# A change to a kernel

A Trainium2 kernel in Tile for eight cores. Each change is traced through the code before it is run; then its result is given, and at the end why.

## The inputs

From the reference program:

~~~python
kernel_name = 'mk_adj_ffn_d2_adj_r2_7ddf5a'
~~~

The reference program's inputs, by name, type and shape, before any split over the cores:

~~~text
x: bfloat16 [3327, 256]
adj: bfloat16 [3327, 3327]
L0_gnn_weight: bfloat16 [256, 256]
L0_gnn_bias: bfloat16 [256]
L0_gnn_node_w: bfloat16 [256, 1]
L0_gnn_edge_w: bfloat16 [256, 256]
L0_ffn_Wg: bfloat16 [256, 8]
L0_ffn_bg: bfloat16 [8]
L0_ffn_W1: bfloat16 [8, 256, 512]
L0_ffn_W3: bfloat16 [8, 256, 512]
L0_ffn_W2: bfloat16 [8, 512, 256]
L1_gnn_W: bfloat16 [256, 256]
L1_gnn_b: bfloat16 [256]
L1_ffn_gate_w: bfloat16 [8, 256]
L1_ffn_w1: bfloat16 [8, 1024, 256]
L1_ffn_b1: bfloat16 [8, 1024]
L1_ffn_w2: bfloat16 [8, 256, 1024]
L1_ffn_b2: bfloat16 [8, 256]
~~~

## The kernel

This version passes the check below.

~~~python
import concourse.bass as bass
import concourse.tile as tile
from concourse import mybir
ALU = mybir.AluOpType
ACT = mybir.ActivationFunctionType
AX = mybir.AxisListType
BF = mybir.dt.bfloat16
F32 = mybir.dt.float32
N = 3327
T = 416
D = 256
R = 8
MT = [128, 128, 128, 32]
NEG = -9000000000000000.0
GROUPS = [list(range(8))]
def input_shard_spec():
    ax = ("core_a", "core_b", "hbm")
    return {
        "L1_ffn_w1": (ax, None, None),
        "L1_ffn_w2": (ax, None, None),
    }
def kernel(tc, ins, outs):
    nc = tc.nc
    out = outs[0]
    because = "rank index is below 8"
    sp_pid = nc.sync.partition_id()
    sp_start = nc.s_assert_within(nc.sync.snap(sp_pid * T), 0, 2912, skip_runtime_bounds_check_because=because)
    sp_last = nc.s_assert_within(nc.sync.snap(sp_pid * T + (T - 1) - sp_pid // 7), 415, N - 1, skip_runtime_bounds_check_because=because)
    ac_pid = nc.scalar.partition_id()
    ac_start = nc.s_assert_within(nc.scalar.snap(ac_pid * T), 0, 2912, skip_runtime_bounds_check_because=because)
    ac_last = nc.s_assert_within(nc.scalar.snap(ac_pid * T + (T - 1) - ac_pid // 7), 415, N - 1, skip_runtime_bounds_check_because=because)
    from contextlib import ExitStack
    with ExitStack() as st:
        cpool = st.enter_context(tc.sbuf_pool(name="const", bufs=1))
        wk = st.enter_context(tc.sbuf_pool(name="work", bufs=2))
        dram = st.enter_context(tc.tile_pool(name="dram", bufs=1, space=bass.MemoryType.DRAM))
        xb = cpool.tile([128, 4, D], BF, name="xb")
        nc.sync.dma_start(out=xb[:, 0:3, :], in_=ins["x"][bass.ds(sp_start, 384), :].rearrange("(g p) d -> p g d", p=128))
        nc.sync.dma_start(out=xb[:31, 3, :], in_=ins["x"][bass.ds(sp_start + 384, 31), :])
        nc.sync.dma_start(out=xb[31:32, 3, :], in_=ins["x"][bass.ds(sp_last, 1), :])
        ew = cpool.tile([128, 2, D], BF, name="ew")
        nc.scalar.dma_start(out=ew[:], in_=ins["L0_gnn_edge_w"][:].rearrange("(k p) c -> p k c", p=128))
        gw = cpool.tile([128, 2, D], BF, name="gw")
        nc.scalar.dma_start(out=gw[:], in_=ins["L0_gnn_weight"][:].rearrange("(k p) c -> p k c", p=128))
        nw = cpool.tile([128, D], BF, name="nw")
        nc.scalar.dma_start(out=nw[:], in_=ins["L0_gnn_node_w"][:].rearrange("d o -> (o d)").partition_broadcast(128))
        bias0 = cpool.tile([128, D], BF, name="bias0")
        nc.scalar.dma_start(out=bias0[:], in_=ins["L0_gnn_bias"][:].partition_broadcast(128))
        w1n = cpool.tile([128, 2, D], BF, name="w1n")
        nc.scalar.dma_start(out=w1n[:], in_=ins["L1_gnn_W"][:].rearrange("(k p) c -> p k c", p=128))
        bias1 = cpool.tile([128, D], BF, name="bias1")
        nc.scalar.dma_start(out=bias1[:], in_=ins["L1_gnn_b"][:].partition_broadcast(128))
        wg = cpool.tile([128, 2, 8], BF, name="wg")
        nc.scalar.dma_start(out=wg[:], in_=ins["L0_ffn_Wg"][:].rearrange("(k p) e -> p k e", p=128))
        bg = cpool.tile([128, 8], BF, name="bg")
        nc.scalar.dma_start(out=bg[:], in_=ins["L0_ffn_bg"][:].partition_broadcast(128))
        gwn = cpool.tile([8, D], BF, name="gwn")
        nc.scalar.dma_start(out=gwn[:], in_=ins["L1_ffn_gate_w"][:])
        b1n = cpool.tile([64, 128], BF, name="b1n")
        nc.scalar.dma_start(out=b1n[:], in_=ins["L1_ffn_b1"][:].rearrange("e (m p) -> (e m) p", p=128))
        b2n = cpool.tile([8, D], BF, name="b2n")
        nc.scalar.dma_start(out=b2n[:], in_=ins["L1_ffn_b2"][:])
        ident = cpool.tile([128, 128], BF, name="ident")
        nc.gpsimd.memset(ident[:], 1.0)
        nc.gpsimd.affine_select(ident[:], ident[:], pattern=[[-1, 128]], compare_op=ALU.is_equal, fill=0.0, base=0, channel_multiplier=1)
        identf = cpool.tile([128, 128], F32, name="identf")
        nc.gpsimd.memset(identf[:], 1.0)
        nc.gpsimd.affine_select(identf[:], identf[:], pattern=[[-1, 128]], compare_op=ALU.is_equal, fill=0.0, base=0, channel_multiplier=1)
        onesf = cpool.tile([128, 128], F32, name="onesf")
        nc.gpsimd.memset(onesf[:], 1.0)
        nhalf = cpool.tile([128, 4], F32, name="nhalf")
        nc.gpsimd.memset(nhalf[:], -0.5)
        x = cpool.tile([128, 4, D], F32, name="x")
        xn = cpool.tile([128, 4, D], BF, name="xn")
        xnT = cpool.tile([128, 2, T], BF, name="xnT")
        adjT = cpool.tile([128, 26, T], BF, name="adjT")
        w0 = cpool.tile([128, 8, 3072], BF, name="w0")
        adj_src = ins["adj"]
        def ln_stats(src):
            mv = wk.tile([128, 4, 2], F32, name="mv")
            nc.gpsimd.memset(mv[:], 1.0)
            for g in range(4):
                m = MT[g]
                s6 = wk.tile([128, 6], F32, name="s6")
                nc.vector.bn_stats(s6[:m, :], src[:m, g, :])
                nc.vector.bn_aggr(mv[:m, g, :], s6[:m, :])
            rstd = wk.tile([128, 4], F32, name="rstd")
            nc.vector.tensor_scalar_add(rstd[:], mv[:, :, 1], 1e-5)
            nc.gpsimd.tensor_tensor(rstd[:], rstd[:], nhalf[:], ALU.pow)
            return mv, rstd
        def ln_apply(dst, src, mv, rstd):
            for g in range(4):
                m = MT[g]
                nc.vector.tensor_scalar(dst[:m, g, :], src[:m, g, :], mv[:m, g, 0:1], rstd[:m, g:g + 1], ALU.subtract, ALU.mult)
        def transpose_x(psp):
            for k in range(2):
                pt = psp.tile([128, 512], BF, name="pt")
                for g in range(4):
                    m = MT[g]
                    nc.tensor.transpose(pt[:, g * 128:g * 128 + m], xn[:m, g, k * 128:(k + 1) * 128], ident[:m, :m])
                nc.vector.tensor_copy(xnT[:, k, :], pt[:, :T])
        with ExitStack() as s2:
            ap = s2.enter_context(tc.sbuf_pool(name="att", bufs=1))
            sp = s2.enter_context(tc.sbuf_pool(name="att2", bufs=2))
            psT = s2.enter_context(tc.psum_pool(name="psT", bufs=2))
            psS = s2.enter_context(tc.psum_pool(name="psS", bufs=4))
            psO = s2.enter_context(tc.psum_pool(name="psO", bufs=2))
            adj = ap.tile([128, 4, N + 1], BF, name="adj")
            nc.vector.memset(adj[:, :, N:N + 1], 0.0)
            for g in range(4):
                m = MT[g]
                eng, stt = (nc.sync, sp_start) if g % 2 == 0 else (nc.scalar, ac_start)
                if g == 3:
                    m = 31
                    eng.dma_start(out=adj[31:32, g, :N], in_=adj_src[bass.ds(ac_last, 1), :])
                eng.dma_start(out=adj[:m, g, :N], in_=adj_src[bass.ds(stt + g * 128, m), :])
            wn = sp.tile([128, 4096], BF, name="wn", tag="S")
            nc.sync.dma_start(out=wn[:, 0:2048].rearrange("p (m d) -> p m d", m=8), in_=ins["L1_ffn_w1"][:].rearrange("o (m p) d -> p (o m) d", p=128))
            nc.scalar.dma_start(out=wn[:, 2048:4096].rearrange("p (k h) -> p k h", k=2), in_=ins["L1_ffn_w2"][:].rearrange("o (k p) h -> p (o k) h", p=128))
            mv, rstd = ln_stats(xb)
            xnf = sp.tile([128, 4, D], F32, name="xnf", tag="P")
            ln_apply(xnf, xb, mv, rstd)
            for g in range(4):
                m = MT[g]
                nc.vector.tensor_copy(xn[:m, g, :], xnf[:m, g, :])
                nc.vector.tensor_tensor(x[:m, g, :], xb[:m, g, :], bias0[:m, :], ALU.add)
            nl = ap.tile([128, 4], F32, name="nl")
            nc.gpsimd.memset(nl[:], -1e30)
            for g in range(4):
                m = MT[g]
                junk = wk.tile([128, D], F32, name="junk", bufs=1)
                nc.vector.scalar_tensor_tensor(junk[:m, :], xnf[:m, g, :], 1.0, nw[:m, :], ALU.mult, ALU.mult, accum_out=nl[:m, g:g + 1])
            transpose_x(psT)
            snd = ap.tile([128, 1600], BF, name="snd")
            srem = ap.tile([32, D], BF, name="srem")
            for c in range(2):
                ps = psS.tile([128, 512], F32, name="ps")
                for k in range(2):
                    nc.tensor.matmul(ps[:, :T], ew[:, k, c * 128:(c + 1) * 128], xnT[:, k, :], start=(k == 0), stop=(k == 1))
                nc.scalar.copy(snd[:, c * T:(c + 1) * T], ps[:, :T])
            for g in range(4):
                m = MT[g]
                ps = psS.tile([128, 512], F32, name="ps")
                for k in range(2):
                    nc.tensor.matmul(ps[:m, :D], xnT[:, k, g * 128:g * 128 + m], gw[:, k, :], start=(k == 0), stop=(k == 1))
                if g < 3:
                    nc.scalar.copy(snd[:, 832 + g * D:832 + (g + 1) * D], ps[:, :D])
                else:
                    nc.scalar.copy(srem[:, :], ps[:32, :D])
            g1 = ap.tile([128, R, 1600], BF, name="g1")
            g1r = ap.tile([128, 2, D], BF, name="g1r")
            g1n = ap.tile([128, R, 4], F32, name="g1n")
            with tc.collective(replica_groups=GROUPS, shared_outs=[g1[:], g1r[:], g1n[:]], sems=1) as cc:
                (recv,) = cc.sems
                tot = 0
                tot += cc.remote_dma_broadcast_einops(g1n[:], nl[:], remote_sem=recv, repeat="R p f -> S p R f")
                tot += cc.remote_dma_broadcast_einops(g1[:], snd[:], remote_sem=recv, repeat="R p f -> S p R f")
                for h in range(2):
                    tot += cc.remote_dma_broadcast_einops(g1r[:, h, :], srem[16 * h:16 * h + 16, :], remote_sem=recv, repeat="R p f -> S (R p) f")
                cc.wait_inc(recv, tot, acquire=[g1[:], g1r[:], g1n[:]])
            for e in range(8):
                nc.vector.tensor_copy(w0[:, e, 0:1], g1r[:, 0, 0:1])
                nc.vector.tensor_copy(w0[:, e, 1024:1025], g1r[:, 0, 0:1])
                nc.vector.tensor_copy(w0[:, e, 2048:2049], g1r[:, 0, 0:1])
                eng = nc.sync if e % 2 == 0 else nc.scalar
                eng.dma_start(out=w0[:, e, 0:1024].rearrange("p (k h) -> p k h", k=2), in_=ins["L0_ffn_W1"][e].rearrange("(k p) h -> p k h", p=128))
                eng.dma_start(out=w0[:, e, 1024:2048].rearrange("p (k h) -> p k h", k=2), in_=ins["L0_ffn_W3"][e].rearrange("(k p) h -> p k h", p=128))
                eng.dma_start(out=w0[:, e, 2048:3072].rearrange("p (m d) -> p m d", m=4), in_=ins["L0_ffn_W2"][e].rearrange("(m p) d -> p m d", p=128))
            def rem_cols(eng, src_ap, m):
                t = wk.tile([128, 256], BF, name="remt", bufs=6)
                sv = src_ap.rearrange("p (r k) -> p r k", k=T)
                for h in range(2):
                    eng.tensor_copy(t[:m, h * 128:(h + 1) * 128].rearrange("p (r k) -> p r k", k=16), sv[:, :, 384 + 16 * h:400 + 16 * h])
                return t
            def tr_cols(dst, src_ap, m, j, rem):
                if j < 24:
                    r, g = divmod(j, 3)
                    c0 = T * r + g * 128
                    v = src_ap[:, c0:c0 + 128]
                else:
                    v = rem[:m, (j - 24) * 128:(j - 23) * 128]
                nc.tensor.transpose(dst, v, ident[:m, :m])
            arem = [rem_cols(nc.gpsimd, adj[:MT[g], g, :], MT[g]) for g in range(4)]
            for j in range(26):
                pt = psT.tile([128, 512], BF, name="pt")
                for g in range(4):
                    m = MT[g]
                    tr_cols(pt[:, g * 128:g * 128 + m], adj[:m, g, :], m, j, arem[g])
                nc.scalar.copy(adjT[:, j, :], pt[:, :T])
            for g in range(4):
                m = MT[g]
                nc.vector.tensor_scalar(adj[:m, g, :N], adj[:m, g, :N], 0.0, NEG, ALU.is_le, ALU.mult)
            wl = cpool.tile([128, 4096], BF, name="wl")
            for k in range(2):
                for q in range(2):
                    pt = psT.tile([128, 512], BF, name="pt")
                    for mm in range(4):
                        m = q * 4 + mm
                        nc.tensor.transpose(pt[:, mm * 128:(mm + 1) * 128], wn[:, m * 256 + k * 128:m * 256 + k * 128 + 128], ident[:])
                    nc.scalar.copy(wl[:, k * 1024 + q * 512:k * 1024 + (q + 1) * 512], pt[:])
            for q in range(4):
                pt = psT.tile([128, 512], BF, name="pt")
                for mm in range(2):
                    for k in range(2):
                        m = q * 2 + mm
                        nc.tensor.transpose(pt[:, (mm * 2 + k) * 128:(mm * 2 + k + 1) * 128], wn[:, 2048 + k * 1024 + m * 128:2048 + k * 1024 + m * 128 + 128], ident[:])
                nc.scalar.copy(wl[:, 2048 + q * 512:2048 + (q + 1) * 512], pt[:])
            na = ap.tile([128, 4], F32, name="na")
            nc.gpsimd.affine_select(g1n[:, 7, 3:4], g1n[:, 7, 3:4], pattern=[[0, 1]], compare_op=ALU.not_equal, fill=-1e30, base=-31, channel_multiplier=1)
            pm = wk.tile([128, 1], F32, name="pm")
            nc.vector.reduce_max(pm[:], g1n[:].rearrange("p r g -> p (r g)"), axis=AX.X)
            ps = psO.tile([128, 512], F32, name="po")
            nc.tensor.transpose(ps[:1, :128], pm[:], identf[:])
            gm = wk.tile([1, 1], F32, name="gm")
            nc.vector.reduce_max(gm[:], ps[:1, :128], axis=AX.X)
            ps = psO.tile([128, 512], F32, name="po")
            nc.tensor.matmul(ps[:, :1], onesf[:1, :], gm[:], start=True, stop=True)
            ngm = wk.tile([128, 1], F32, name="ngm")
            nc.vector.tensor_scalar_mul(ngm[:], ps[:, :1], -1.0)
            ex = wk.tile([128, 32], F32, name="ex")
            exs = wk.tile([128, 1], F32, name="exs")
            nc.scalar.activation(ex[:], g1n[:].rearrange("p r g -> p (r g)"), ACT.Exp, bias=ngm[:], accum_out=exs[:])
            ps = psO.tile([128, 512], F32, name="po")
            nc.tensor.matmul(ps[:, :1], onesf[:], exs[:], start=True, stop=True)
            rs = wk.tile([128, 1], F32, name="rs")
            nc.vector.reciprocal(rs[:], ps[:, :1])
            nc.scalar.activation(na[:], nl[:], ACT.Exp, bias=ngm[:])
            nc.vector.tensor_scalar(na[:], na[:], rs[:], None, ALU.mult)
            for g in range(4):
                m = MT[g]
                S = sp.tile([128, N], F32, name="S", tag="S")
                mx = wk.tile([128, R], F32, name="mx")
                for r in range(R):
                    c0 = T * r
                    n = T - 1 if r == 7 else T
                    ps = psS.tile([128, 512], F32, name="ps")
                    for c in range(2):
                        nc.tensor.matmul(ps[:m, :n], snd[:, c * T + g * 128:c * T + g * 128 + m], g1[:, r, c * T:c * T + n], start=(c == 0), stop=(c == 1))
                    nc.vector.tensor_tensor_reduce(S[:m, c0:c0 + n], ps[:m, :n], adj[:m, g, c0:c0 + n], 1.0, -3e38, ALU.add, ALU.max, mx[:m, r:r + 1])
                nm = wk.tile([128, 1], F32, name="nm")
                nc.vector.tensor_reduce(nm[:m], mx[:m, :], AX.X, ALU.max, negate=True)
                P = sp.tile([128, N + 1], BF, name="P", tag="P")
                nc.gpsimd.memset(P[:m, N:N + 1], 0.0)
                sm = wk.tile([128, 1], F32, name="sm")
                nc.scalar.activation(P[:m, :N], S[:m, :], ACT.Exp, bias=nm[:m], accum_out=sm[:m])
                prem = rem_cols(nc.vector, P[:m, :], m)
                AT = sp.tile([128, 26, 128], BF, name="AT", bufs=1)
                for q in range(7):
                    js = list(range(q * 4, min(26, q * 4 + 4)))
                    pt = psT.tile([128, 512], BF, name="pt")
                    ptv = pt[:].rearrange("p (j i) -> p j i", i=128)
                    for i, j in enumerate(js):
                        tr_cols(ptv[:, i, :m], P[:m, :], m, j, prem)
                    nc.vector.tensor_tensor(AT[:, js[0]:js[-1] + 1, :m], ptv[:, :len(js), :m], adjT[:, js[0]:js[-1] + 1, g * 128:g * 128 + m], ALU.mult)
                po = psO.tile([128, 512], F32, name="po")
                for j in range(26):
                    if j < 24:
                        r, gg = divmod(j, 3)
                        rhs = g1[:, r, 832 + gg * D:832 + (gg + 1) * D]
                    else:
                        rhs = g1r[:, j - 24, :]
                    nc.tensor.matmul(po[:m, :D], AT[:, j, :m], rhs, start=(j == 0), stop=(j == 25))
                sc = wk.tile([128, 1], F32, name="sc")
                nc.vector.reciprocal(sc[:m], sm[:m])
                nc.vector.tensor_tensor(sc[:m], sc[:m], na[:m, g:g + 1], ALU.mult)
                nc.vector.scalar_tensor_tensor(x[:m, g, :], po[:m, :D], sc[:m], x[:m, g, :], ALU.mult, ALU.add)
        fp = st.enter_context(tc.sbuf_pool(name="ffn", bufs=2))
        psT = st.enter_context(tc.psum_pool(name="psT2", bufs=2))
        psH = st.enter_context(tc.psum_pool(name="psH", bufs=4))
        psY = st.enter_context(tc.psum_pool(name="psY", bufs=2))
        w1p = st.enter_context(tc.sbuf_pool(name="w1p", bufs=1))
        wL = w1p.tile([128, R, 4096], BF, name="wL")
        with tc.collective(replica_groups=GROUPS, shared_outs=[wL[:]], sems=1) as cc:
            (recv,) = cc.sems
            tot = cc.remote_dma_broadcast_einops(wL[:], wl[:], remote_sem=recv, repeat="R p f -> S p R f")
            cc.wait_inc(recv, tot, acquire=[wL[:]])
        w1T = cpool.tile([128, 2, D], BF, name="w1T")
        for k in range(2):
            pt = psT.tile([128, 512], BF, name="pt")
            for k2 in range(2):
                nc.tensor.transpose(pt[:, k2 * 128:(k2 + 1) * 128], w1n[:, k2, k * 128:(k + 1) * 128], ident[:])
            nc.vector.tensor_copy(w1T[:, k, :], pt[:, :D])
        gT1 = cpool.tile([128, 2, 8], BF, name="gT1")
        pt = psT.tile([128, 512], BF, name="pt")
        for k in range(2):
            nc.tensor.transpose(pt[:, k * 8:(k + 1) * 8], gwn[:, k * 128:(k + 1) * 128], ident[:8, :8])
        nc.vector.tensor_copy(gT1[:].rearrange("p k e -> p (k e)"), pt[:, :16])
        b1T = cpool.tile([128, 64], F32, name="b1T")
        pt = psT.tile([128, 512], BF, name="pt")
        nc.tensor.transpose(pt[:, :64], b1n[:], ident[:64, :64])
        nc.vector.tensor_copy(b1T[:], pt[:, :64])
        def gates(wgt, bgt):
            gt = wk.tile([128, 4, 8], F32, name="gt")
            for g in range(4):
                m = MT[g]
                ps = psY.tile([128, 512], F32, name="py")
                for k in range(2):
                    nc.tensor.matmul(ps[:m, :8], xnT[:, k, g * 128:g * 128 + m], wgt[:, k, :], start=(k == 0), stop=(k == 1))
                lg = wk.tile([128, 8], F32, name="lg")
                if bgt is not None:
                    nc.vector.tensor_tensor(lg[:m], ps[:m, :8], bgt[:m, :], ALU.add)
                else:
                    nc.vector.tensor_copy(lg[:m], ps[:m, :8])
                t8 = wk.tile([128, 8], F32, name="t8")
                nc.vector.max(t8[:m], lg[:m])
                nb = wk.tile([128, 1], F32, name="nb")
                nc.vector.tensor_scalar(nb[:m], t8[:m, 0:1], t8[:m, 1:2], -0.5, ALU.add, ALU.mult)
                th = wk.tile([128, 8], F32, name="th")
                nc.scalar.activation(th[:m], lg[:m], ACT.Tanh, bias=nb[:m])
                nc.vector.tensor_scalar(th[:m], th[:m], 0.5, 0.5, ALU.mult, ALU.add)
                nc.vector.scalar_tensor_tensor(gt[:m, g, :], lg[:m], t8[:m, 1:2], th[:m], ALU.is_ge, ALU.mult)
            return gt
        mv, rstd = ln_stats(x)
        ln_apply(xn, x, mv, rstd)
        transpose_x(psT)
        gt = gates(wg, bg)
        for e in range(8):
            hT = fp.tile([128, 4, T], BF, name="hT")
            for m4 in range(4):
                pa = psH.tile([128, 512], F32, name="ph")
                pb = psH.tile([128, 512], F32, name="ph")
                for k in range(2):
                    nc.tensor.matmul(pa[:, :T], w0[:, e, k * 512 + m4 * 128:k * 512 + m4 * 128 + 128], xnT[:, k, :], start=(k == 0), stop=(k == 1))
                for k in range(2):
                    nc.tensor.matmul(pb[:, :T], w0[:, e, 1024 + k * 512 + m4 * 128:1024 + k * 512 + m4 * 128 + 128], xnT[:, k, :], start=(k == 0), stop=(k == 1))
                sl = fp.tile([128, T], F32, name="sl")
                nc.scalar.activation(sl[:], pa[:, :T], ACT.Silu)
                nc.vector.tensor_tensor(hT[:, m4, :], pb[:, :T], sl[:], ALU.mult)
            for g in range(4):
                m = MT[g]
                py = psY.tile([128, 512], F32, name="py")
                for m4 in range(4):
                    nc.tensor.matmul(py[:m, :D], hT[:, m4, g * 128:g * 128 + m], w0[:, e, 2048 + m4 * D:2048 + (m4 + 1) * D], start=(m4 == 0), stop=(m4 == 3))
                nc.vector.scalar_tensor_tensor(x[:m, g, :], py[:m, :D], gt[:m, g, e:e + 1], x[:m, g, :], ALU.mult, ALU.add)
        mv, rstd = ln_stats(x)
        ln_apply(xn, x, mv, rstd)
        g2 = w1p.tile([128, R, 3 * D], BF, name="g2")
        g2r = w1p.tile([128, 2, D], BF, name="g2r")
        with tc.collective(replica_groups=GROUPS, shared_outs=[g2[:], g2r[:]], sems=1) as cc:
            (recv,) = cc.sems
            tot = cc.remote_dma_broadcast_einops(g2[:], xn[:, 0:3, :].rearrange("p g d -> p (g d)"), remote_sem=recv, repeat="R p f -> S p R f")
            for h in range(2):
                tot += cc.remote_dma_broadcast_einops(g2r[:, h, :], xn[16 * h:16 * h + 16, 3, :], remote_sem=recv, repeat="R p f -> S (R p) f")
            cc.wait_inc(recv, tot, acquire=[g2[:], g2r[:]])
        aggT = cpool.tile([128, 2, T], BF, name="aggT")
        pz = [psH.tile([128, 512], F32, name="ph") for _ in range(2)]
        for j in range(26):
            for c in range(2):
                if j < 24:
                    r, gg = divmod(j, 3)
                    lh = g2[:, r, gg * D + c * 128:gg * D + c * 128 + 128]
                else:
                    lh = g2r[:, j - 24, c * 128:(c + 1) * 128]
                nc.tensor.matmul(pz[c][:, :T], lh, adjT[:, j, :], start=(j == 0), stop=(j == 25))
        for c in range(2):
            nc.scalar.copy(aggT[:, c, :], pz[c][:, :T])
        for g in range(4):
            m = MT[g]
            py = psY.tile([128, 512], F32, name="py")
            for c in range(2):
                nc.tensor.matmul(py[:m, :D], aggT[:, c, g * 128:g * 128 + m], w1T[:, c, :], start=(c == 0), stop=(c == 1))
            t = fp.tile([128, D], F32, name="t")
            nc.vector.tensor_tensor(t[:m], py[:m, :D], bias1[:m, :], ALU.add)
            nc.vector.scalar_tensor_tensor(x[:m, g, :], t[:m], 0.0, x[:m, g, :], ALU.max, ALU.add)
        mv, rstd = ln_stats(x)
        ln_apply(xn, x, mv, rstd)
        transpose_x(psT)
        gt = gates(gT1, None)
        gtb = wk.tile([128, 4, 8], BF, name="gtb")
        gTt = wk.tile([8, T], BF, name="gTt")
        pt = psT.tile([128, 512], BF, name="pt")
        for g in range(4):
            m = MT[g]
            nc.vector.tensor_copy(gtb[:m, g, :], gt[:m, g, :])
            nc.tensor.transpose(pt[:8, g * 128:g * 128 + m], gtb[:m, g, :], ident[:m, :m])
        nc.vector.tensor_copy(gTt[:], pt[:8, :T])
        for g in range(4):
            m = MT[g]
            py = psY.tile([128, 512], F32, name="py")
            nc.tensor.matmul(py[:m, :D], gTt[:, g * 128:g * 128 + m], b2n[:], start=True, stop=True)
            nc.vector.tensor_tensor(x[:m, g, :], py[:m, :D], x[:m, g, :], ALU.add)
        for e in range(8):
            hT = fp.tile([128, 8, T], BF, name="hT1")
            for m8 in range(8):
                pa = psH.tile([128, 512], F32, name="ph")
                for k in range(2):
                    nc.tensor.matmul(pa[:, :T], wL[:, e, k * 1024 + m8 * 128:k * 1024 + m8 * 128 + 128], xnT[:, k, :], start=(k == 0), stop=(k == 1))
                nc.scalar.activation(hT[:, m8, :], pa[:, :T], ACT.Gelu, bias=b1T[:, e * 8 + m8:e * 8 + m8 + 1])
            for g in range(4):
                m = MT[g]
                py = psY.tile([128, 512], F32, name="py")
                for m8 in range(8):
                    nc.tensor.matmul(py[:m, :D], hT[:, m8, g * 128:g * 128 + m], wL[:, e, 2048 + m8 * D:2048 + (m8 + 1) * D], start=(m8 == 0), stop=(m8 == 7))
                nc.vector.scalar_tensor_tensor(x[:m, g, :], py[:m, :D], gt[:m, g, e:e + 1], x[:m, g, :], ALU.mult, ALU.add)
        ob = cpool.tile([128, 4, D], BF, name="ob")
        for g in range(4):
            m = MT[g]
            nc.vector.tensor_copy(ob[:m, g, :], x[:m, g, :])
        od = dram.tile([R, T, D], BF, name="od")
        with tc.collective(replica_groups=GROUPS, shared_outs=[od[:]], sems=1) as cc:
            (recv,) = cc.sems
            tot = 0
            for g in range(4):
                m = MT[g]
                tot += cc.remote_dma_broadcast_einops(od[:, g * 128:g * 128 + m, :], ob[:m, g, :], remote_sem=recv, repeat="R p f -> S R p f")
            cc.wait_inc(recv, tot, acquire=[od[:]])
        nc.sync.dma_start(out=out[0:4 * T, :], in_=od[0:4].rearrange("r t d -> (r t) d"))
        nc.scalar.dma_start(out=out[4 * T:N, :], in_=od[4:8].rearrange("r t d -> (r t) d")[:N - 4 * T, :])
~~~

## The check

Each version is built for the chip and then run in the instruction-level simulator with its race detector on. The run must end, and the outputs must be finite and agree with the reference within bounds. A version can fail by a data race, a semaphore race, a deadlock, NaN or inf, wrong values, a read of memory that it has not written, or a refusal by the build. The simulator fills memory that was never written with NaN and refuses most reads of bytes that still belong to an earlier tile. Tile gives a tile its slot at its first write; tiles of one tag take their slots in the order in which the code first writes them, while other ready work may be reordered; a deadlock over slots is found when the kernel is built. The race detector takes semaphore waits and drains, with what follows from them, as order. Queue order serves between TensorE's matmuls and transposes, except in the row-tile case below; on another engine it does not order a compute instruction's write after an earlier compute instruction's read, whatever the distance. It also counts as data races, when nothing orders them, two engines on one PSUM bank and 32-partition quadrant, reads included; two matmuls from different row tiles of one tiling mode into one bank and quadrant; and two Pool instructions in which different Q7 cores both read or both write the same 16 partitions, the cores being counted from each operand's start partition. A wait on an engine's compute instruction covers its earlier compute instructions. Most reads of SBUF or PSUM bytes last written under another tensor's name are refused, padding included.

## Change 1, to the kernel above

~~~diff
--- before.py
+++ after.py
@@ -6,6 +6,9 @@
 AX = mybir.AxisListType
 BF = mybir.dt.bfloat16
 F32 = mybir.dt.float32
+F16 = mybir.dt.float16
+ET = mybir.EngineType
+NS = 896
 N = 3327
 T = 416
 D = 256
@@ -34,17 +37,19 @@
         cpool = st.enter_context(tc.sbuf_pool(name="const", bufs=1))
         wk = st.enter_context(tc.sbuf_pool(name="work", bufs=2))
         dram = st.enter_context(tc.tile_pool(name="dram", bufs=1, space=bass.MemoryType.DRAM))
-        xb = cpool.tile([128, 4, D], BF, name="xb")
+        s2 = ExitStack()
+        ap = s2.enter_context(tc.sbuf_pool(name="att", bufs=1))
+        xb = cpool.tile([128, 4, D], BF, name="xb", tag="xb")
         nc.sync.dma_start(out=xb[:, 0:3, :], in_=ins["x"][bass.ds(sp_start, 384), :].rearrange("(g p) d -> p g d", p=128))
         nc.sync.dma_start(out=xb[:31, 3, :], in_=ins["x"][bass.ds(sp_start + 384, 31), :])
         nc.sync.dma_start(out=xb[31:32, 3, :], in_=ins["x"][bass.ds(sp_last, 1), :])
-        ew = cpool.tile([128, 2, D], BF, name="ew")
+        ew = ap.tile([128, 2, D], BF, name="ew")
         nc.scalar.dma_start(out=ew[:], in_=ins["L0_gnn_edge_w"][:].rearrange("(k p) c -> p k c", p=128))
-        gw = cpool.tile([128, 2, D], BF, name="gw")
+        gw = ap.tile([128, 2, D], BF, name="gw")
         nc.scalar.dma_start(out=gw[:], in_=ins["L0_gnn_weight"][:].rearrange("(k p) c -> p k c", p=128))
-        nw = cpool.tile([128, D], BF, name="nw")
+        nw = ap.tile([128, D], BF, name="nw")
         nc.scalar.dma_start(out=nw[:], in_=ins["L0_gnn_node_w"][:].rearrange("d o -> (o d)").partition_broadcast(128))
-        bias0 = cpool.tile([128, D], BF, name="bias0")
+        bias0 = ap.tile([128, D], BF, name="bias0")
         nc.scalar.dma_start(out=bias0[:], in_=ins["L0_gnn_bias"][:].partition_broadcast(128))
         w1n = cpool.tile([128, 2, D], BF, name="w1n")
         nc.scalar.dma_start(out=w1n[:], in_=ins["L1_gnn_W"][:].rearrange("(k p) c -> p k c", p=128))
@@ -74,7 +79,7 @@
         xn = cpool.tile([128, 4, D], BF, name="xn")
         xnT = cpool.tile([128, 2, T], BF, name="xnT")
         adjT = cpool.tile([128, 26, T], BF, name="adjT")
-        w0 = cpool.tile([128, 8, 3072], BF, name="w0")
+        w0 = cpool.tile([128, 8, 3072], BF, name="w0", tag="w0")
         adj_src = ins["adj"]
         def ln_stats(src):
             mv = wk.tile([128, 4, 2], F32, name="mv")
@@ -99,8 +104,7 @@
                     m = MT[g]
                     nc.tensor.transpose(pt[:, g * 128:g * 128 + m], xn[:m, g, k * 128:(k + 1) * 128], ident[:m, :m])
                 nc.vector.tensor_copy(xnT[:, k, :], pt[:, :T])
-        with ExitStack() as s2:
-            ap = s2.enter_context(tc.sbuf_pool(name="att", bufs=1))
+        with s2:
             sp = s2.enter_context(tc.sbuf_pool(name="att2", bufs=2))
             psT = s2.enter_context(tc.psum_pool(name="psT", bufs=2))
             psS = s2.enter_context(tc.psum_pool(name="psS", bufs=4))
@@ -128,7 +132,7 @@
             nc.gpsimd.memset(nl[:], -1e30)
             for g in range(4):
                 m = MT[g]
-                junk = wk.tile([128, D], F32, name="junk", bufs=1)
+                junk = ap.tile([128, D], F32, name="junk")
                 nc.vector.scalar_tensor_tensor(junk[:m, :], xnf[:m, g, :], 1.0, nw[:m, :], ALU.mult, ALU.mult, accum_out=nl[:m, g:g + 1])
             transpose_x(psT)
             snd = ap.tile([128, 1600], BF, name="snd")
@@ -190,7 +194,7 @@
             for g in range(4):
                 m = MT[g]
                 nc.vector.tensor_scalar(adj[:m, g, :N], adj[:m, g, :N], 0.0, NEG, ALU.is_le, ALU.mult)
-            wl = cpool.tile([128, 4096], BF, name="wl")
+            wl = cpool.tile([128, 4096], BF, name="wl", tag="wl")
             for k in range(2):
                 for q in range(2):
                     pt = psT.tile([128, 512], BF, name="pt")
@@ -274,6 +278,22 @@
             (recv,) = cc.sems
             tot = cc.remote_dma_broadcast_einops(wL[:], wl[:], remote_sem=recv, repeat="R p f -> S p R f")
             cc.wait_inc(recv, tot, acquire=[wL[:]])
+        ohp = st.enter_context(tc.sbuf_pool(name="ohp", bufs=1))
+        ioti = ohp.tile([128, NS], mybir.dt.int32, name="ioti", tag="oh")
+        nc.gpsimd.iota(ioti[:], pattern=[[1, NS]], base=0, channel_multiplier=0)
+        iot = ohp.tile([128, NS], F16, name="iot")
+        nc.gpsimd.tensor_copy(iot[:], ioti[:])
+        iot8 = ohp.tile([128, 8], F32, name="iot8")
+        nc.gpsimd.tensor_copy(iot8[:], ioti[:, 0:8])
+        onesb = ohp.tile([128, 128], BF, name="onesb")
+        nc.gpsimd.memset(onesb[:], 1.0)
+        tri = ohp.tile([128, 128], BF, name="tri")
+        nc.gpsimd.affine_select(tri[:], onesb[:], pattern=[[1, 128]], compare_op=ALU.is_gt, fill=0.0, base=0, channel_multiplier=-1)
+        yTp = cpool.tile([128, 2, 3 * T], BF, name="yTp", tag="wl")
+        hbp = [[ohp.tile([128, T], BF, name=f"hb{w}_{i}") for i in range(2)] for w in range(2)]
+        for w in range(2):
+            for i in range(2):
+                nc.gpsimd.memset(hbp[w][i][:], 0.0)
         w1T = cpool.tile([128, 2, D], BF, name="w1T")
         for k in range(2):
             pt = psT.tile([128, 512], BF, name="pt")
@@ -285,63 +305,195 @@
         for k in range(2):
             nc.tensor.transpose(pt[:, k * 8:(k + 1) * 8], gwn[:, k * 128:(k + 1) * 128], ident[:8, :8])
         nc.vector.tensor_copy(gT1[:].rearrange("p k e -> p (k e)"), pt[:, :16])
+        b2T = cpool.tile([128, 2, 8], F32, name="b2T")
+        pt = psT.tile([128, 512], BF, name="pt")
+        for k in range(2):
+            nc.tensor.transpose(pt[:, k * 8:(k + 1) * 8], b2n[:, k * 128:(k + 1) * 128], ident[:8, :8])
+        nc.vector.tensor_copy(b2T[:].rearrange("p k e -> p (k e)"), pt[:, :16])
         b1T = cpool.tile([128, 64], F32, name="b1T")
         pt = psT.tile([128, 512], BF, name="pt")
         nc.tensor.transpose(pt[:, :64], b1n[:], ident[:64, :64])
         nc.vector.tensor_copy(b1T[:], pt[:, :64])
-        def gates(wgt, bgt):
-            gt = wk.tile([128, 4, 8], F32, name="gt")
-            for g in range(4):
-                m = MT[g]
-                ps = psY.tile([128, 512], F32, name="py")
+        def route(layer, wgt, bgt):
+            lg = wk.tile([128, 4, 8], F32, name="lg")
+            nc.gpsimd.memset(lg[:], 0.0)
+            ps = psY.tile([128, 512], F32, name="py")
+            for g in range(4):
+                m = MT[g]
                 for k in range(2):
-                    nc.tensor.matmul(ps[:m, :8], xnT[:, k, g * 128:g * 128 + m], wgt[:, k, :], start=(k == 0), stop=(k == 1))
-                lg = wk.tile([128, 8], F32, name="lg")
+                    nc.tensor.matmul(ps[:m, g * 8:g * 8 + 8], xnT[:, k, g * 128:g * 128 + m], wgt[:, k, :], start=(k == 0), stop=(k == 1))
+            for g in range(4):
+                m = MT[g]
                 if bgt is not None:
-                    nc.vector.tensor_tensor(lg[:m], ps[:m, :8], bgt[:m, :], ALU.add)
+                    nc.vector.tensor_tensor(lg[:m, g, :], ps[:m, g * 8:g * 8 + 8], bgt[:m, :], ALU.add)
                 else:
-                    nc.vector.tensor_copy(lg[:m], ps[:m, :8])
-                t8 = wk.tile([128, 8], F32, name="t8")
-                nc.vector.max(t8[:m], lg[:m])
-                nb = wk.tile([128, 1], F32, name="nb")
-                nc.vector.tensor_scalar(nb[:m], t8[:m, 0:1], t8[:m, 1:2], -0.5, ALU.add, ALU.mult)
-                th = wk.tile([128, 8], F32, name="th")
-                nc.scalar.activation(th[:m], lg[:m], ACT.Tanh, bias=nb[:m])
-                nc.vector.tensor_scalar(th[:m], th[:m], 0.5, 0.5, ALU.mult, ALU.add)
-                nc.vector.scalar_tensor_tensor(gt[:m, g, :], lg[:m], t8[:m, 1:2], th[:m], ALU.is_ge, ALU.mult)
-            return gt
+                    nc.vector.tensor_copy(lg[:m, g, :], ps[:m, g * 8:g * 8 + 8])
+            t8 = wk.tile([128, 4, 8], F32, name="t8")
+            ix = wk.tile([128, 4, 8], mybir.dt.uint32, name="ix")
+            for g in range(4):
+                nc.vector.max(t8[:, g, :], lg[:, g, :])
+            for g in range(4):
+                nc.vector.max_index(ix[:, g, :], t8[:, g, :], lg[:, g, :])
+            ixf = wk.tile([128, 4, 2], F32, name="ixf")
+            nc.vector.tensor_copy(ixf[:], ix[:, :, 0:2])
+            i8b = iot8[:].unsqueeze(1).to_broadcast([128, 4, 8])
+            sel1 = wk.tile([128, 4, 8], F32, name="sel1")
+            sel2 = wk.tile([128, 4, 8], F32, name="sel2")
+            sel = wk.tile([128, 4, 8], BF, name="sel")
+            nc.vector.tensor_tensor(sel1[:], i8b, ixf[:, :, 0:1].to_broadcast([128, 4, 8]), ALU.is_equal)
+            nc.vector.tensor_tensor(sel2[:], i8b, ixf[:, :, 1:2].to_broadcast([128, 4, 8]), ALU.is_equal)
+            nc.vector.tensor_tensor(sel[:], sel1[:], sel2[:], ALU.add)
+            pc = psY.tile([128, 512], F32, name="py")
+            for g in range(4):
+                m = MT[g]
+                nc.tensor.matmul(pc[:, 32:40], onesb[:m, :], sel[:m, g, :], start=(g == 0), stop=(g == 3))
+            for g in range(4):
+                m = MT[g]
+                for g2 in range(g):
+                    nc.tensor.matmul(pc[:m, g * 8:g * 8 + 8], onesb[:, :m], sel[:, g2, :], start=(g2 == 0), stop=False)
+                nc.tensor.matmul(pc[:m, g * 8:g * 8 + 8], tri[:m, :m], sel[:m, g, :], start=(g == 0), stop=True)
+            cnt = wk.tile([128, 8], F32, name="cnt")
+            nc.vector.tensor_copy(cnt[:], pc[:, 32:40])
+            inc = wk.tile([128, 8], F32, name="inc")
+            nc.vector.tensor_tensor_scan(inc[:], onesf[:, 0:8], cnt[:], 0.0, ALU.mult, ALU.add)
+            off = wk.tile([128, 8], F32, name="off")
+            nc.vector.tensor_tensor(off[:], inc[:], cnt[:], ALU.subtract)
+            iv = wk.tile([128, 16], mybir.dt.int32, name="iv")
+            nc.vector.tensor_scalar(iv[:, 0:8], cnt[:], 1.0, None, ALU.max)
+            nc.vector.tensor_copy(iv[:, 8:16], off[:])
+            sl = wk.tile([128, 4, 8], F32, name="slot")
+            nc.gpsimd.memset(sl[:], 0.0)
+            for g in range(4):
+                m = MT[g]
+                nc.vector.tensor_tensor(sl[:m, g, :], pc[:m, g * 8:g * 8 + 8], off[:m, :], ALU.add)
+            s12 = wk.tile([128, 2, 4], F32, name="s12")
+            for i, sx in enumerate((sel1, sel2)):
+                tmp = wk.tile([128, 4, 8], F32, name="stmp")
+                nc.vector.tensor_tensor(tmp[:], sx[:], sl[:], ALU.mult)
+                nc.vector.tensor_reduce(s12[:, i, :], tmp[:], AX.X, ALU.add)
+            pr = wk.tile([128, 2, 4], F32, name="pr")
+            dv = wk.tile([128, 4], F32, name="dv")
+            nc.vector.tensor_tensor(dv[:], t8[:, :, 0], t8[:, :, 1], ALU.subtract)
+            th = wk.tile([128, 4], F32, name="th")
+            nc.scalar.activation(th[:], dv[:], ACT.Tanh, scale=0.5)
+            nc.vector.tensor_scalar(pr[:, 0, :], th[:], 0.5, 0.5, ALU.mult, ALU.add)
+            nc.vector.tensor_scalar(pr[:, 1, :], th[:], -0.5, 0.5, ALU.mult, ALU.add)
+            oh = ohp.tile([128, 2, 4, NS], BF, name="oh", tag="oh")
+            for g in range(4):
+                m = MT[g]
+                o2 = fp.tile([128, NS], BF, name="o2", bufs=1)
+                nc.vector.tensor_scalar(oh[:m, 0, g, :], iot[:m, :], s12[:m, 0, g:g + 1], pr[:m, 0, g:g + 1], ALU.is_equal, ALU.mult)
+                nc.vector.tensor_scalar(o2[:m], iot[:m, :], s12[:m, 1, g:g + 1], pr[:m, 1, g:g + 1], ALU.is_equal, ALU.mult)
+                nc.vector.tensor_tensor(oh[:m, 0, g, :], oh[:m, 0, g, :], o2[:m], ALU.add)
+                nc.vector.tensor_scalar(oh[:m, 1, g, :], oh[:m, 0, g, :], 0.0, None, ALU.is_gt)
+            base = 8 * layer
+            nreg = {}
+            for eng, et in ((nc.tensor, ET.PE), (nc.scalar, ET.Activation)):
+                vals = []
+                for q in range(2):
+                    _, v = nc.values_load_multi_w_load_instructions(iv[0:1, q * 4:q * 4 + 4], engines=[et], min_val=1, max_val=T, skip_runtime_bounds_check_because="counts of at most T tokens")
+                    vals += list(v)
+                srs = [eng.shape_register(base + e) for e in range(8)]
+                for q in range(2):
+                    eng.move_shape(srs[q * 4:q * 4 + 4], [[(1, vals[q * 4 + i])] for i in range(4)])
+                nreg[et] = srs
+            offs = {}
+            for et in (ET.DVE, ET.Activation):
+                vals = []
+                for q in range(2):
+                    _, v = nc.values_load_multi_w_load_instructions(iv[0:1, 8 + q * 4:8 + q * 4 + 4], engines=[et], min_val=0, max_val=2 * T, skip_runtime_bounds_check_because="counts of at most T tokens")
+                    vals += list(v)
+                offs[et] = vals
+            xgp = ohp.tile([128, 2, 3 * T], BF, name="xgp", tag="xgp")
+            nc.gpsimd.memset(xgp[:, :, 2 * T:], 0.0)
+            for k in range(2):
+                for c in range(2):
+                    ps = psH.tile([128, 512], F32, name="ph")
+                    for g in range(4):
+                        m = MT[g]
+                        nc.tensor.matmul(ps[:, :T], xn[:m, g, k * 128:(k + 1) * 128], oh[:m, 1, g, c * T:(c + 1) * T], start=(g == 0), stop=(g == 3))
+                    if c == 0:
+                        nc.vector.tensor_copy(xgp[:, k, c * T:(c + 1) * T], ps[:, :T])
+                    else:
+                        nc.scalar.copy(xgp[:, k, c * T:(c + 1) * T], ps[:, :T])
+            return oh, xgp, nreg, offs
+        def gate_transposes(oh):
+            PT = ohp.tile([128, 7, T], BF, name="PT")
+            for t in range(7):
+                pt = psT.tile([128, 512], BF, name="pt")
+                for g in range(4):
+                    m = MT[g]
+                    nc.tensor.transpose(pt[:, g * 128:g * 128 + m], oh[:m, 0, g, t * 128:(t + 1) * 128], ident[:m, :m])
+                nc.scalar.copy(PT[:, t, :], pt[:, :T])
+            return PT
+        def combine(PT):
+            ysc = ohp.tile([128, 7, D], BF, name="ysc", tag="xgp")
+            for t in range(7):
+                pt = psT.tile([128, 512], BF, name="pt")
+                for k in range(2):
+                    nc.tensor.transpose(pt[:, k * 128:(k + 1) * 128], yTp[:, k, t * 128:(t + 1) * 128], ident[:])
+                nc.vector.tensor_copy(ysc[:, t, :], pt[:, :D])
+            for g in range(4):
+                m = MT[g]
+                py = psY.tile([128, 512], F32, name="py")
+                for t in range(7):
+                    nc.tensor.matmul(py[:m, :D], PT[:, t, g * 128:g * 128 + m], ysc[:, t, :], start=(t == 0), stop=(t == 6))
+                nc.vector.tensor_tensor(x[:m, g, :], py[:m, :D], x[:m, g, :], ALU.add)
+        def unpack(e, xgp, offs):
+            xe = fp.tile([128, 2, T], BF, name="xe")
+            nc.vector.tensor_copy(xe[:], xgp[:, :, bass.ds(offs[ET.DVE][e], T)])
+            return xe
+        def sh(ap, srs, e):
+            return ap.shape_from_register(srs[e])
         mv, rstd = ln_stats(x)
         ln_apply(xn, x, mv, rstd)
         transpose_x(psT)
-        gt = gates(wg, bg)
-        for e in range(8):
+        oh, xgp, nreg, offs = route(0, wg, bg)
+        PR, AR = nreg[ET.PE], nreg[ET.Activation]
+        PT = gate_transposes(oh)
+        def l0_up(e):
+            xe = unpack(e, xgp, offs)
             hT = fp.tile([128, 4, T], BF, name="hT")
             for m4 in range(4):
-                pa = psH.tile([128, 512], F32, name="ph")
-                pb = psH.tile([128, 512], F32, name="ph")
-                for k in range(2):
-                    nc.tensor.matmul(pa[:, :T], w0[:, e, k * 512 + m4 * 128:k * 512 + m4 * 128 + 128], xnT[:, k, :], start=(k == 0), stop=(k == 1))
-                for k in range(2):
-                    nc.tensor.matmul(pb[:, :T], w0[:, e, 1024 + k * 512 + m4 * 128:1024 + k * 512 + m4 * 128 + 128], xnT[:, k, :], start=(k == 0), stop=(k == 1))
-                sl = fp.tile([128, T], F32, name="sl")
-                nc.scalar.activation(sl[:], pa[:, :T], ACT.Silu)
-                nc.vector.tensor_tensor(hT[:, m4, :], pb[:, :T], sl[:], ALU.mult)
-            for g in range(4):
-                m = MT[g]
+                hh = []
+                for w in range(2):
+                    pa = psH.tile([128, 512], F32, name="ph")
+                    for k in range(2):
+                        c0 = w * 1024 + k * 512 + m4 * 128
+                        nc.tensor.matmul(sh(pa[:, :T], PR, e), w0[:, e, c0:c0 + 128], sh(xe[:, k, :], PR, e), start=(k == 0), stop=(k == 1))
+                    hb = hbp[w][(e * 4 + m4) % 2]
+                    nc.scalar.activation(sh(hb[:], AR, e), sh(pa[:, :T], AR, e), ACT.Silu if w == 0 else ACT.Identity)
+                    hh.append(hb)
+                nc.vector.tensor_tensor(hT[:, m4, :], hh[0][:], hh[1][:], ALU.mult)
+            return hT
+        def l0_down(e, hT):
+            for k in range(2):
                 py = psY.tile([128, 512], F32, name="py")
                 for m4 in range(4):
-                    nc.tensor.matmul(py[:m, :D], hT[:, m4, g * 128:g * 128 + m], w0[:, e, 2048 + m4 * D:2048 + (m4 + 1) * D], start=(m4 == 0), stop=(m4 == 3))
-                nc.vector.scalar_tensor_tensor(x[:m, g, :], py[:m, :D], gt[:m, g, e:e + 1], x[:m, g, :], ALU.mult, ALU.add)
+                    c0 = 2048 + m4 * D + k * 128
+                    nc.tensor.matmul(sh(py[:, :T], PR, e), w0[:, e, c0:c0 + 128], sh(hT[:, m4, :], PR, e), start=(m4 == 0), stop=(m4 == 3))
+                nc.scalar.copy(yTp[:, k, bass.ds(offs[ET.Activation][e], T)], py[:, :T])
+        prev = None
+        for e in range(8):
+            hT = l0_up(e)
+            if prev is not None:
+                l0_down(e - 1, prev)
+            prev = hT
+        l0_down(7, prev)
+        nc.gpsimd.memset(yTp[:, :, 2 * T:NS], 0.0)
+        combine(PT)
         mv, rstd = ln_stats(x)
         ln_apply(xn, x, mv, rstd)
-        g2 = w1p.tile([128, R, 3 * D], BF, name="g2")
-        g2r = w1p.tile([128, 2, D], BF, name="g2r")
-        with tc.collective(replica_groups=GROUPS, shared_outs=[g2[:], g2r[:]], sems=1) as cc:
+        wb = cpool.tile([128, 24576], BF, name="wb", tag="w0")
+        g2 = wb[:, 0:6144].rearrange("p (r f) -> p r f", r=8)
+        g2r = wb[:, 6144:6656].rearrange("p (h f) -> p h f", h=2)
+        h1T = [wb[:, 8192 + 3328 * i:8192 + 3328 * (i + 1)].rearrange("p (m t) -> p m t", m=8) for i in range(2)]
+        with tc.collective(replica_groups=GROUPS, shared_outs=[wb[:]], sems=1) as cc:
             (recv,) = cc.sems
-            tot = cc.remote_dma_broadcast_einops(g2[:], xn[:, 0:3, :].rearrange("p g d -> p (g d)"), remote_sem=recv, repeat="R p f -> S p R f")
+            tot = cc.remote_dma_broadcast_einops(g2, xn[:, 0:3, :].rearrange("p g d -> p (g d)"), remote_sem=recv, repeat="R p f -> S p R f")
             for h in range(2):
                 tot += cc.remote_dma_broadcast_einops(g2r[:, h, :], xn[16 * h:16 * h + 16, 3, :], remote_sem=recv, repeat="R p f -> S (R p) f")
-            cc.wait_inc(recv, tot, acquire=[g2[:], g2r[:]])
+            cc.wait_inc(recv, tot, acquire=[wb[:]])
         aggT = cpool.tile([128, 2, T], BF, name="aggT")
         pz = [psH.tile([128, 512], F32, name="ph") for _ in range(2)]
         for j in range(26):
@@ -359,40 +511,42 @@
             py = psY.tile([128, 512], F32, name="py")
             for c in range(2):
                 nc.tensor.matmul(py[:m, :D], aggT[:, c, g * 128:g * 128 + m], w1T[:, c, :], start=(c == 0), stop=(c == 1))
-            t = fp.tile([128, D], F32, name="t")
+            t = wb[:, 16384 + 512 * (g % 2):16896 + 512 * (g % 2)].bitcast(F32)
             nc.vector.tensor_tensor(t[:m], py[:m, :D], bias1[:m, :], ALU.add)
             nc.vector.scalar_tensor_tensor(x[:m, g, :], t[:m], 0.0, x[:m, g, :], ALU.max, ALU.add)
         mv, rstd = ln_stats(x)
         ln_apply(xn, x, mv, rstd)
         transpose_x(psT)
-        gt = gates(gT1, None)
-        gtb = wk.tile([128, 4, 8], BF, name="gtb")
-        gTt = wk.tile([8, T], BF, name="gTt")
-        pt = psT.tile([128, 512], BF, name="pt")
-        for g in range(4):
-            m = MT[g]
-            nc.vector.tensor_copy(gtb[:m, g, :], gt[:m, g, :])
-            nc.tensor.transpose(pt[:8, g * 128:g * 128 + m], gtb[:m, g, :], ident[:m, :m])
-        nc.vector.tensor_copy(gTt[:], pt[:8, :T])
-        for g in range(4):
-            m = MT[g]
-            py = psY.tile([128, 512], F32, name="py")
-            nc.tensor.matmul(py[:m, :D], gTt[:, g * 128:g * 128 + m], b2n[:], start=True, stop=True)
-            nc.vector.tensor_tensor(x[:m, g, :], py[:m, :D], x[:m, g, :], ALU.add)
-        for e in range(8):
-            hT = fp.tile([128, 8, T], BF, name="hT1")
+        oh, xgp, nreg, offs = route(1, gT1, None)
+        PR, AR = nreg[ET.PE], nreg[ET.Activation]
+        PT = gate_transposes(oh)
+        def l1_up(e):
+            xe = unpack(e, xgp, offs)
+            hT = h1T[e % 2]
             for m8 in range(8):
                 pa = psH.tile([128, 512], F32, name="ph")
                 for k in range(2):
-                    nc.tensor.matmul(pa[:, :T], wL[:, e, k * 1024 + m8 * 128:k * 1024 + m8 * 128 + 128], xnT[:, k, :], start=(k == 0), stop=(k == 1))
-                nc.scalar.activation(hT[:, m8, :], pa[:, :T], ACT.Gelu, bias=b1T[:, e * 8 + m8:e * 8 + m8 + 1])
-            for g in range(4):
-                m = MT[g]
+                    c0 = k * 1024 + m8 * 128
+                    nc.tensor.matmul(sh(pa[:, :T], PR, e), wL[:, e, c0:c0 + 128], sh(xe[:, k, :], PR, e), start=(k == 0), stop=(k == 1))
+                nc.scalar.activation(sh(hT[:, m8, :], AR, e), sh(pa[:, :T], AR, e), ACT.Gelu, bias=b1T[:, e * 8 + m8:e * 8 + m8 + 1])
+            return hT
+        def l1_down(e, hT):
+            for k in range(2):
                 py = psY.tile([128, 512], F32, name="py")
                 for m8 in range(8):
-                    nc.tensor.matmul(py[:m, :D], hT[:, m8, g * 128:g * 128 + m], wL[:, e, 2048 + m8 * D:2048 + (m8 + 1) * D], start=(m8 == 0), stop=(m8 == 7))
-                nc.vector.scalar_tensor_tensor(x[:m, g, :], py[:m, :D], gt[:m, g, e:e + 1], x[:m, g, :], ALU.mult, ALU.add)
-        ob = cpool.tile([128, 4, D], BF, name="ob")
+                    c0 = 2048 + m8 * D + k * 128
+                    nc.tensor.matmul(sh(py[:, :T], PR, e), wL[:, e, c0:c0 + 128], sh(hT[:, m8, :], PR, e), start=(m8 == 0), stop=(m8 == 7))
+                nc.vector.tensor_scalar(yTp[:, k, bass.ds(offs[ET.DVE][e], T)], py[:, :T], b2T[:, k, e:e + 1], None, ALU.add)
+        prev = None
+        for e in range(8):
+            hT = l1_up(e)
+            if prev is not None:
+                l1_down(e - 1, prev)
+            prev = hT
+        l1_down(7, prev)
+        nc.gpsimd.memset(yTp[:, :, 2 * T:NS], 0.0)
+        combine(PT)
+        ob = cpool.tile([128, 4, D], BF, name="ob", tag="xb")
         for g in range(4):
             m = MT[g]
             nc.vector.tensor_copy(ob[:m, g, :], x[:m, g, :])
~~~

### Trace

1. The diff, hunk by hunk.
- Constants: `F16`, `ET`, `NS = 896`.
- Pool `att` opens early and takes `ew`, `gw`, `nw`, `bias0` and `junk`; `xb`, `w0` and `wl` get explicit tags.
- After the wL collective: pool `ohp`, iota tiles, `tri`, `onesb`, `yTp` (tag `wl`), four `hb` tiles.
- `b2T` is added. `gates` becomes `route`, with `gate_transposes`, `combine`, `unpack` and `sh`; registers hold counts and offsets.
- Layer 0 loop: `l0_up`/`l0_down` with shape registers on `ph` and `py` banks.
- `wb` (tag `w0`) holds g2, g2r, h1T and t.
- Layer 1 loop likewise; `ob` takes tag `xb`.

2. Space, in bytes per partition. Const: 35648 up to `adjT`, + 49152 (w0) + 8192 (wl) + 3040 (w1T, gT1, b2T, b1T, aggT) = 96032. `ohp`: 14336+1792+32+512+3328+5824+4992 = 30816. `ffn`: hT 6656 + o2 1792 + xe 3328 = 11776. wL is 65536. `work`: about 6656 with route's small tiles. Total about 210816 against about 208 KiB usable (the Trainium skill's SBUF page). The attention phase has `att` near 61232 plus `att2` 46592 = 107824, just under the later 108128. The sum fits by about 2 KiB.

3. Shared slots. Does `oh` overwrite `ioti` early? `iot` and `iot8` are copied before `oh` is first written, so the slot can be released. `yTp` follows `wl`, whose last reader is the wL broadcast. `ysc` follows `xgp`, whose last reader is `unpack(7)`, ahead of `combine` in code order. `wb` follows `w0`, last read by `l0_down(7)`; the collective lists `wb[:]` in shared_outs. `ob` follows `xb`, last read in attention. No cyclic slot wait appears.

4. Views of `wb`. g2 is 0:6144 and g2r 6144:6656. h1T[0] is 8192:11520, h1T[1] 11520:14848. t uses 16384:16896 and 16896:17408, that is 256 fp32 each. Nothing overlaps. t is written by `nc.vector.tensor_tensor(t[:m], ...)` before its read.

5. Routing. `lg` is memset, so the pad rows of g=3 are finite. `pc[:, 32:40]` closes its group before the groups at columns g*8 start; a later start clears bits and not data (PSUM page). For g=3 three matmuls with `onesb[:, :32]` precede the `tri` one, giving a running rank. `cnt` is on all 128 rows; `inc` minus `cnt` gives exclusive offsets. The counts sum to 2*416 = 832, below NS = 896. fp16 holds 0..895 exactly.

6. Zero counts. `iv` takes max(cnt, 1), so an unused expert runs with one column. Its result at off[e] is overwritten by the next expert, since off[e+1] = off[e], or, for e=7, by the final memset of `yTp` from 832. Equal or saturated gates: if pr[1] is 0, `oh[1]` drops a token whose weight is 0. Values hold.

7. `xgp` coverage. Columns 0:832 come from two copies of T = 416, and 832:1248 from the memset. `unpack` reads off..off+416, at most 1248. Every byte is written under `xgp`.

8. hb coverage. The activation writes only n columns of `hb`, while `nc.vector.tensor_tensor(hT[:, m4, :], hh[0][:], hh[1][:], ALU.mult)` reads all 416. The four tiles are memset to 0.0 once and kept, so the tail is an older finite value under the same name. This partial write is covered.

9. `ph` tiles: `sh(pa[:, :T], PR, e)` is written and `sh(pa[:, :T], AR, e)` read. Both registers are loaded from the same `iv` values, so the read has exactly n columns. In layer 1 `h1T` is written and read at the same n. Covered.

10. `py` in `l0_down`. Write: `nc.tensor.matmul(sh(py[:, :T], PR, e), ...)`, n columns. Read: `nc.scalar.copy(yTp[:, k, bass.ds(offs[ET.Activation][e], T)], py[:, :T])`, all 416 columns. With 832 assignments over 8 experts the average n is 104. Who writes columns n..415 of this `py` tile? No memset of `py` exists, and the four m4 matmuls all use the same n. A start flag clears bits, not data, over the bank (PSUM page), so it supplies no values.

11. What lies in those columns? psT2, psH and psY repeat the 2, 4 and 2 banks of psT, psS and psO. If assigned in that order, psY lies on psO's banks. There `po` was written at most in `po[:m, :D]`, columns 0:256. Later `py` tiles in route wrote only columns below 40. So for e=0 with n near 104, columns 104..255 were last written as `po`, and 256..415 were possibly never written. With another bank placement, the columns would hold another pool's tile, still not this `py`.

12. Does the value matter? The garbage lands at yTp off+n..off+415. Expert e+1 starts at off+n and overwrites the first 416 columns from there; after e=7 the tail from 832 up to NS is covered by `nc.gpsimd.memset(yTp[:, :, 2 * T:NS], 0.0)`. `combine` reads 0:896. So the final numbers would be right, on hardware as well. The check, however, refuses the read itself: bytes belonging to an earlier tile, or never written. The tail's harmlessness does not close it.

13. Middle and last trips. At e=3, k=0, the `py` slot was last used by an earlier expert's tile of the same tag; its columns beyond n are under an earlier tile's name or were never written. At e=7 the same. In layer 1, `nc.vector.tensor_scalar(yTp[...], py[:, :T], b2T[:, k, e:e + 1], ...)` repeats the full-width read. The slots by then have also carried `combine`'s `py[:m, :D]`, again only 256 columns.

14. Could a register-shaped write count as the full static shape? The printed lines do not show that; the care taken with the `hb` memsets points to only n columns being written. This is the remaining uncertainty.

15. Other accesses: ACT writes to `yTp` overlap between experts at dynamic offsets, and `combine` reads them on TensorE; Tile sees the writes through `yTp` and orders the engines. PSUM reads are by ACT and VectorE only; Pool touches only SBUF. No race is found.

16. Weighing. The only fault followed to its end is the `py[:, :T]` read past the n columns written, first met in `l0_down(0, ...)`, on every schedule unless expert 0 receives 416 tokens. If the bytes were never written they are NaN on the way, but the refusal of the read is the nearer class. The forecast is a read of stale or unwritten PSUM.

Verdict before the run: it reads memory that it has not written, or goes out of bounds (chance of passing: 33 in 100).

### Result

The version read memory that it had not written, or went out of bounds.

~~~text
concourse.bass_interp.WorkerFailure: Worker process crashed during simulation: 1 (exit code 1), 2 (exit code 1), 3 (exit code 1), 4 (exit code 1), 5 (exit code 1), 6 (exit code 1), 7 (exit code 1), 8 (exit code 1)
Worker 1 raised RuntimeError: Attempt to read data for psum tensor py_1445 (id: 146) accessed memory that's potentially conflicting with
- po_752 (line 259, id: 77)
- po_982 (line 259, id: 109)
(The other workers' errors are in this exception's `raised`, and on stderr.)
~~~

## Trying a fix

Step 10 found this: `py_1445` is read by `py[:, :T]` beyond its n written columns, likely in `l0_down`, and the bytes still belong to `po_752` and `po_982`. All 416 columns need a write under `py`; `l1_down` has the same slip.

~~~diff
--- before.py
+++ after.py
@@ -470,4 +470,5 @@
             for k in range(2):
                 py = psY.tile([128, 512], F32, name="py")
+                nc.vector.memset(py[:, :T], 0.0)
                 for m4 in range(4):
                     c0 = 2048 + m4 * D + k * 128
@@ -534,4 +535,5 @@
             for k in range(2):
                 py = psY.tile([128, 512], F32, name="py")
+                nc.vector.memset(py[:, :T], 0.0)
                 for m8 in range(8):
                     c0 = 2048 + m8 * D + k * 128
~~~

Each `memset` writes all 416 columns that the evacuation reads. The first matmul then overwrites its n columns and leaves zeros, or `b2T` after the add, in a tail that the next expert or the final memset of `yTp` covers as far as `combine` reads it. Tile orders VectorE before TensorE on the bank, and no space is added. The remaining risk is a hidden fault in the register-shaped code that the early crash kept from running. Chance of passing: 77 in 100.

The patched version passed the check.

The run confirms that giving all 416 columns a write under `py` closes the fault; neither hunk was tested alone, and the patched version was not run on a chip. The patch cures the fault for the check and keeps the whole change. It adds 32 memsets, each ahead of its matmuls. The zeros they write are overwritten or discarded, so by the code they serve only the check and change no result. Tiles kept and zeroed once, as the `hb` tiles are, would be another place to mend.

## Why change 1 failed

The rule is the check's: most reads of bytes last written under another tensor's name are refused, whatever becomes of the values. A matmul narrowed by a shape register writes only its n columns, and a fresh `psY` tile brings none of its own.

Before the change no register narrowed a write. From `psY` the kernel read only `py[:m, :D]` and `ps[:m, :8]`, the columns its matmuls had written.

What the read brings from the columns past n is, as far as `combine` reads `yTp`, overwritten there by the next expert or by the final memset before that.

On a chip. Only the checker objects to this; by the code and the pages no harm to the result on a chip follows (not run).

The trace in hindsight. Steps 10 to 13 decided it: they set the count-wide matmul against the full-width read. Step 11's placement of `psY` over the old `po` banks was a guess, and the names in the message bear it out for the tile that was refused. Step 14's doubt, whether a shaped write counts as full width, is settled: it does not. Step 2's sum holds: its printed terms give 96032, and `aggT` 1664, `w1T` 1024, `gT1` 32, `b2T` 64 and `b1T` 256 make the 3040. Step 12 rightly kept the harmless values apart from the refused read. The pass of the patched version agrees with step 15, which found no race.

To carry over. When a register-held shape narrows the writes to a fresh tile, in PSUM or SBUF, compare every later read's width with the narrowed write, and find who wrote the remaining columns under that tile's name, even where the values are overwritten afterwards.
